# A change to a kernel

A Trainium2 kernel in Tile. Each change is traced through the code before it is run; then its result is given, and at the end why.

## The inputs

From the reference program:

~~~python
kernel_name = 'mk_conv_attn_hybrid_d4_conv_nchw256_e68af1'
~~~

The reference program's inputs, by name, type and shape:

~~~text
x: float32 [4, 256, 32, 32]
L0_conv_norm_g: float32 [256]
L0_conv_norm_b: float32 [256]
L0_conv_in_w: float32 [772, 256]
L0_conv_conv_w: float32 [512, 4]
L0_conv_conv_b: float32 [512]
L0_conv_dt_bias: float32 [4]
L0_conv_A_log: float32 [4]
L0_conv_Dp: float32 [4]
L0_conv_rms_w: float32 [256]
L0_conv_out_w: float32 [256, 256]
L0_conv_se1_w: float32 [64, 256]
L0_conv_se1_b: float32 [64]
L0_conv_se2_w: float32 [256, 64]
L0_conv_se2_b: float32 [256]
L1_conv_g_w: float32 [1, 256]
L1_conv_g_b: float32 [1]
L1_conv_theta_w: float32 [1, 256]
L1_conv_theta_b: float32 [1]
L1_conv_phi_w: float32 [1, 256]
L1_conv_phi_b: float32 [1]
L1_conv_w_w: float32 [256, 1]
L1_conv_w_b: float32 [256]
L1_conv_bn_gamma: float32 [256]
L1_conv_bn_beta: float32 [256]
L2_attn_Wq: float32 [256, 256]
L2_attn_bq: float32 [256]
L2_attn_Wk: float32 [256, 256]
L2_attn_bk: float32 [256]
L2_attn_Wv: float32 [256, 256]
L2_attn_bv: float32 [256]
L2_ffn_Wg: float32 [256, 8]
L2_ffn_bg: float32 [8]
L2_ffn_W1: float32 [8, 256, 1024]
L2_ffn_b1: float32 [8, 1024]
L2_ffn_W2: float32 [8, 1024, 256]
L2_ffn_b2: float32 [8, 256]
L3_attn_W_qk: float32 [2, 256, 256]
L3_attn_b_qk: float32 [2, 256]
L3_attn_W_v: float32 [256, 256]
L3_attn_b_v: float32 [256]
L3_attn_gamma: float32 [256]
L3_attn_beta: float32 [256]
L3_ffn_U_i: float32 [256, 256]
L3_ffn_V_i: float32 [256, 256]
L3_ffn_b_i: float32 [256]
L3_ffn_U_f: float32 [256, 256]
L3_ffn_V_f: float32 [256, 256]
L3_ffn_b_f: float32 [256]
L3_ffn_U_c: float32 [256, 256]
L3_ffn_V_c: float32 [256, 256]
L3_ffn_b_c: float32 [256]
L3_ffn_U_o: float32 [256, 256]
L3_ffn_V_o: float32 [256, 256]
L3_ffn_b_o: float32 [256]
~~~

## The kernel

This version passes the check below. Parts that the changes do not touch are left out, as marked.

~~~python
from contextlib import ExitStack
from types import SimpleNamespace
import concourse.bass as bass
import concourse.tile as tile
from concourse import mybir
from concourse._compat import with_exitstack
from concourse.masks import make_identity, make_lower_triangular, make_upper_triangular
F32 = mybir.dt.float32
AF = mybir.ActivationFunctionType
ALU = mybir.AluOpType
AX = mybir.AxisListType
PSUM = bass.MemoryType.PSUM
P = 128
B = 4
L = 1024
T = B * L
D = 256
C = D // P
W = 512
NBLK = T // W
BPI = L // W
NT = T // P
TPI = L // P
TPB = W // P
EPS = 1e-5
NH = 4
HD = 64
NXBC = 4
DCONV = 4
NSE = 64
E = 8
HID = 1024
NHC = HID // P
NG = 3
NJ = 4
COLS = {
    "norm_g": 2, "norm_b": 2, "conv_w": 16, "conv_b": 4, "rms_w": 2, "se1_b": 1, "se2_b": 2,
    "g_w": 2, "theta_w": 2, "phi_w": 2, "w_w": 2, "w_b": 2, "bn_gamma": 2, "bn_beta": 2,
    "bq": 2, "bk": 2, "b1": 64, "b_qk": 4, "gamma": 2, "beta": 2,
}
ROWS = {
# ... lines 42 to 44 left out
NCOL = sum(COLS.values())
NROW = sum(ROWS.values())
NW = {"w_l0": 260 + 512 + 256 + 64, "w_l2": 768 + 8, "w_l3": 768, "w_u": 768, "w_v": 768}
ZDT = D + NH
def _bc(ap, axis, n):
    a = ap.unsqueeze(axis)
    shape = list(a.shape)
    shape[axis] = n
    return a.to_broadcast(shape)
def _setup(s):
    nc = s.nc
    s.x = s.const.tile([P, C, B, L], F32, name="x")
# ... lines 57 to 59 left out
    s.xt = s.x.rearrange("p c b l -> p c (b l)")
    cols = s.const.tile([P, NCOL], F32, name="cols")
    nc.scalar.dma_start(cols, s.d["cols"])
    rows = s.const.tile([P, NROW], F32, name="rows")
    nc.scalar.dma_start(rows, s.d["rows"].to_broadcast([P, NROW]))
    s.col, s.row = {}, {}
    for held, sizes, src in ((s.col, COLS, cols), (s.row, ROWS, rows)):
        at = 0
# ... lines 68 to 70 left out
    s.ident = s.const.tile([P, P], F32, name="ident")
    make_identity(nc, s.ident)
    s.upper = s.const.tile([P, P], F32, name="upper")
    make_upper_triangular(nc, s.upper, diag=True)
    s.lower = s.const.tile([P, P], F32, name="lower")
    make_lower_triangular(nc, s.lower, diag=False)
    s.ones = s.const.tile([P, P], F32, name="ones")
    nc.vector.memset(s.ones, 1.0)
    s.avg = s.const.tile([P, P], F32, name="avg")
    nc.vector.memset(s.avg, 1.0 / D)
    s.avg_row = s.const.tile([P, 2 * NBLK - 1], F32, name="avg_row")
    nc.vector.memset(s.avg_row, 0.0)
    nc.vector.memset(s.avg_row[:, NBLK - 1 : NBLK], 1.0 / D)
    s.spread = s.const.tile([NBLK, NBLK, P], F32, name="spread")
    nc.vector.tensor_copy(s.spread, _bc(s.ident[:NBLK, :NBLK], 2, P))
    s.rank = s.const.tile([P, E], F32, name="rank")
    for e in range(E):
        nc.vector.memset(s.rank[:, e : e + 1], float(E - e))
    s.eps = s.const.tile([P, 1], F32, name="eps")
    nc.vector.memset(s.eps, EPS)
def _weights(s, name):
    w = s.wpool.tile([P, C, NW[name]], F32, name=name, tag="w")
    s.nc.scalar.dma_start(w, s.d[name].rearrange("(k p) n -> p k n", p=P))
    return w
def _layernorm(s, u, block=None):
    block = block or (lambda i: u[:, :, bass.ts(i, W)])
    nc = s.nc
    with ExitStack() as ctx:
        pool = ctx.enter_context(s.tc.tile_pool(name="ln", bufs=2))
        ps = ctx.enter_context(s.tc.tile_pool(name="ln_ps", bufs=2, space=PSUM))
        ps1 = ctx.enter_context(s.tc.tile_pool(name="ln_ps1", bufs=1, space=PSUM))
        var = ps1.tile([NBLK, W], F32, name="var")
        for i in range(NBLK):
            t = bass.ts(i, W)
            mean = ps.tile([P, W], F32, name="mean")
            for k in range(C):
                nc.tensor.matmul(mean, s.avg, s.xt[:, k, t], start=k == 0, stop=k == C - 1)
            nc.vector.tensor_sub(block(i), s.xt[:, :, t], _bc(mean, 1, C))
            sq = pool.tile([P, C, W], F32, name="sq")
            nc.scalar.activation(sq, block(i), AF.Square)
            for k in range(C):
                nc.tensor.matmul(
                    var,
                    s.avg_row[:, NBLK - 1 - i : 2 * NBLK - 1 - i],
                    sq[:, k, :],
                    start=i == 0 and k == 0,
                    stop=i == NBLK - 1 and k == C - 1,
                )
        std = pool.tile([NBLK, W], F32, name="std", bufs=1)
        nc.scalar.activation(std, var, AF.Sqrt, bias=s.eps[:NBLK])
        rstd = pool.tile([NBLK, W], F32, name="rstd", bufs=1)
        nc.vector.reciprocal(rstd, std)
        for i in range(NBLK):
            wide = ps.tile([P, W], F32, name="wide")
            nc.tensor.matmul(wide, s.spread[:, i, :], rstd, start=True, stop=True)
            nc.vector.tensor_mul(block(i), block(i), _bc(wide, 1, C))
def _layer0(s):
# ... lines 128 to 131 left out
    with ExitStack() as ctx:
        keep = ctx.enter_context(tc.tile_pool(name="l0_keep", bufs=1))
        se2 = keep.tile([NSE, D], F32, name="se2")
        nc.scalar.dma_start(se2, s.d["w_se2"])
        xbc = keep.tile([P, NXBC, B, DCONV - 1 + L], F32, name="xbc")
        nc.gpsimd.memset(xbc[:, :, :, : DCONV - 1], 0.0)
        zs = keep.tile([P, NT, D], F32, name="zs")
        dtr = keep.tile([P, NT, NH], F32, name="dtr")
        with ExitStack() as proj:
            upool = proj.enter_context(tc.tile_pool(name="l0_u", bufs=1))
            u = upool.tile([P, C, T], F32, name="u")
# ... lines 143 to 148 left out
            ps = proj.enter_context(tc.tile_pool(name="l0_ps", bufs=4, space=PSUM))
            for i in range(NBLK):
                b, t0 = divmod(i * W, L)
                for m in range(NXBC):
                    px = ps.tile([P, W], F32, name="px")
# ... lines 154 to 163 left out
                for n in range(i * TPB, (i + 1) * TPB):
                    pz = ps.tile([P, ZDT], F32, name="pz")
# ... lines 166 to 172 left out
        with tc.tile_pool(name="l0_conv", bufs=2) as pool:
            for b in range(B):
                for m in range(NXBC):
                    acc = pool.tile([P, L], F32, name="acc")
# ... lines 177 to 187 left out
        dt, decay, total, tail = _decays(s, keep, dtr)
        _scan(s, xbc, zs, dt, decay, total, tail)
        _out_and_se(s, zs, w_out, w_se1, se2)
def _decays(s, keep, dtr):
    nc, tc = s.nc, s.tc
    shape = [P, NT, NH]
    dt = keep.tile(shape, F32, name="dt")
    a = keep.tile(shape, F32, name="a")
    head = keep.tile(shape, F32, name="head")
    total = keep.tile(shape, F32, name="total")
    tail = keep.tile(shape, F32, name="tail")
    with ExitStack() as ctx:
        pool = ctx.enter_context(tc.tile_pool(name="dec", bufs=1))
        ps = ctx.enter_context(tc.tile_pool(name="dec_ps", bufs=3, space=PSUM))
        e = pool.tile(shape, F32, name="e")
        nc.vector.scalar_tensor_tensor(e, dtr, -1.0, dtr, ALU.mult, ALU.max)
        nc.scalar.activation(e, e, AF.Exp, scale=-1.0)
        e1 = pool.tile(shape, F32, name="e1")
        nc.vector.tensor_scalar_add(e1, e, 1.0)
        num = pool.tile(shape, F32, name="num")
        nc.scalar.activation(num, e1, AF.Ln)
        none = pool.tile(shape, F32, name="none")
        nc.vector.tensor_single_scalar(none, e1, 1.0, ALU.is_equal)
        nc.vector.tensor_add(num, num, none)
        den = pool.tile(shape, F32, name="den")
# ... lines 213 to 217 left out
        na = pool.tile([P, NH], F32, name="na")
        nc.scalar.activation(na, s.row["A_log"], AF.Exp)
        nc.vector.scalar_tensor_tensor(a, dt, -1.0, _bc(na, 1, NT), ALU.mult, ALU.mult)
        flat = a.rearrange("p n h -> p (n h)")
        for mat, dst in ((s.upper, head), (s.ones, total), (s.lower, tail)):
            p = ps.tile([P, NT * NH], F32, name="p")
# ... lines 224 to 227 left out
def _scan(s, xbc, zs, dt, decay, total, tail):
# ... lines 229 to 231 left out
    with ExitStack() as ctx:
        keep = ctx.enter_context(tc.tile_pool(name="ssm_state", bufs=1))
        pool = ctx.enter_context(tc.tile_pool(name="ssm", bufs=2))
        ps = ctx.enter_context(tc.tile_pool(name="ssm_ps", bufs=2, space=PSUM))
        states = [keep.tile([P, NH, HD], F32, name=f"state{b}") for b in range(B)]
        for c in range(TPI):
            t = slice(off + c * P, off + (c + 1) * P)
            for b in range(B):
# ... lines 240 to 242 left out
                ptr = ps.tile([P, 4, P], F32, name="ptr")
# ... lines 244 to 246 left out
                xb = pool.tile([P, 3, P], F32, name="xb")
                nc.scalar.copy(xb, ptr[:, :3, :])
                gm = pool.tile([P, P], F32, name="gm")
                nc.vector.tensor_mul(gm, ptr[:, 3, :], s.upper)
                xh = xb[:, :2, :].rearrange("p c (h d) -> p (c h) d", d=HD)
                au = pool.tile([P, NH, P], F32, name="au")
                nc.gpsimd.tensor_mul(au, _bc(s.upper, 1, NH), _bc(a[:, n, :], 2, P))
                pd = ps.tile([P, NH, P], F32, name="pd")
                nc.tensor.matmul(pd, s.lower, au, start=True, stop=True)
                m_h = pool.tile([P, NH, P], F32, name="m_h")
                nc.scalar.activation(m_h, pd, AF.Exp)
                nc.vector.tensor_mul(m_h, m_h, _bc(gm, 1, NH))
                xdt = pool.tile([P, NH, HD], F32, name="xdt")
                nc.gpsimd.tensor_mul(xdt, xh, _bc(dt[:, n, :], 2, HD))
                py = ps.tile([P, NH, HD], F32, name="py")
                for h in range(NH):
                    nc.tensor.matmul(py[:, h, :], m_h[:, h, :], xdt[:, h, :], start=True, stop=True)
                y = pool.tile([P, NH, HD], F32, name="y")
                nc.gpsimd.tensor_mul(y, xh, _bc(s.row["Dp"], 2, HD))
                nc.vector.tensor_add(y, y, py)
                xw = pool.tile([P, NH, HD], F32, name="xw")
                nc.gpsimd.tensor_mul(xw, xh, _bc(tail[:, n, :], 2, HD))
                pst = ps.tile([P, 2, NH, HD], F32, name="pst")
                if c > 0:
                    nc.tensor.matmul(pst[:, 0], cT, state, start=True, stop=True)
                    y_in = pool.tile([P, NH, HD], F32, name="y_in")
# ... lines 273 to 282 left out
def _out_and_se(s, y, w_out, w_se1, se2):
    nc, tc = s.nc, s.tc
    with ExitStack() as ctx:
        keep = ctx.enter_context(tc.tile_pool(name="out_keep", bufs=1))
        pool = ctx.enter_context(tc.tile_pool(name="out", bufs=2))
        ps = ctx.enter_context(tc.tile_pool(name="out_ps", bufs=2, space=PSUM))
        ss = keep.tile([P, NT], F32, name="ss")
        for n in range(NT):
            sq = pool.tile([P, D], F32, name="sq")
            nc.scalar.activation(sq, y[:, n, :], AF.Square, accum_out=ss[:, n : n + 1])
        rstd = keep.tile([P, NT], F32, name="rstd")
        nc.scalar.activation(rstd, ss, AF.Sqrt, bias=s.eps, scale=1.0 / D)
        nc.vector.reciprocal(rstd, rstd)
        o = keep.tile([P, C, T], F32, name="o")
        part = keep.tile([P, C, NBLK], F32, name="part")
        for i in range(NBLK):
            yT = pool.tile([P, C, W], F32, name="yT")
            for n in range(i * TPB, (i + 1) * TPB):
                nc.vector.tensor_scalar_mul(y[:, n, :], y[:, n, :], rstd[:, n : n + 1])
            for k in range(C):
                pt = ps.tile([P, TPB, P], F32, name="pt")
# ... lines 304 to 308 left out
            for m in range(C):
                po = ps.tile([P, W], F32, name="po")
# ... lines 311 to 317 left out
        pooled = keep.tile([P, C, B], F32, name="pooled")
# ... lines 319 to 322 left out
        p1 = ps.tile([NSE, B], F32, name="p1", bufs=1)
        for k in range(C):
            nc.tensor.matmul(p1, w_se1[:, k, :], pooled[:, k, :], start=k == 0, stop=k == C - 1)
        hdn = keep.tile([NSE, B], F32, name="hdn")
        nc.scalar.activation(hdn, p1, AF.Relu, bias=s.col["se1_b"][:NSE])
        for m in range(C):
            p2 = ps.tile([P, B], F32, name="p2", bufs=1)
            nc.tensor.matmul(p2, se2[:, bass.ts(m, P)], hdn, start=True, stop=True)
            att = pool.tile([P, B], F32, name="att")
# ... lines 332 to 337 left out
def _layer1(s):
    nc, tc = s.nc, s.tc
    with ExitStack() as ctx:
        keep = ctx.enter_context(tc.tile_pool(name="l1_keep", bufs=1))
        pool = ctx.enter_context(tc.tile_pool(name="l1", bufs=2))
        ps = ctx.enter_context(tc.tile_pool(name="l1_ps", bufs=2, space=PSUM))
        wide = {}
        for name in ("theta", "phi", "g"):
            wide[name] = keep.tile([P, C, P], F32, name=f"{name}_wide")
# ... lines 347 to 350 left out
        y = keep.tile([P, B, L], F32, name="y")
        dot = keep.tile([P, NBLK], F32, name="dot")
        for i in range(NBLK):
            b, t0 = divmod(i * W, L)
            p = {}
            for name in ("theta", "phi", "g"):
                p[name] = ps.tile([P, W], F32, name=f"p_{name}")
# ... lines 358 to 365 left out
            phi = pool.tile([P, W], F32, name="phi")
# ... lines 367 to 370 left out
        dots = keep.tile([P, B], F32, name="dots")
# ... lines 372 to 376 left out
        for c in range(C):
            wy = pool.tile([P, NBLK, W], F32, name="wy")
# ... lines 379 to 389 left out
def _batchnorm(s, pool, v, gamma):
    nc = s.nc
    n = v.shape[1]
    stats = pool.tile([P, n, nc.vector.BN_STATS_DIM], F32, name=f"bn_stats{n}")
    for i in range(n):
        nc.vector.bn_stats(stats[:, i, :], v[:, i, :])
    mv = pool.tile([P, 2], F32, name=f"bn_mv{n}")
    nc.vector.bn_aggr(mv, stats.rearrange("p n d -> p (n d)"))
    scale = pool.tile([P, 1], F32, name=f"bn_scale{n}")
# ... lines 399 to 402 left out
def _layer2_attention(s):
    nc, tc = s.nc, s.tc
    w = _weights(s, "w_l2")
    s.w_gate = w[:, :, 768:776]
    scale = D**-0.5
    with ExitStack() as ctx:
        keep = ctx.enter_context(tc.tile_pool(name="l2_keep", bufs=1))
        u = keep.tile([P, C, T], F32, name="u")
        _layernorm(s, u)
        pool = ctx.enter_context(tc.tile_pool(name="l2", bufs=2))
        small = ctx.enter_context(tc.tile_pool(name="l2_small", bufs=4))
        ps = ctx.enter_context(tc.tile_pool(name="l2_ps", bufs=2, space=PSUM))
        for b in range(B):
            qk = pool.tile([P, 2, C, L], F32, name="qk")
            for j, bias in enumerate(("bq", "bk")):
                for m in range(C):
                    for i in range(BPI):
                        p = ps.tile([P, W], F32, name="p_mm")
# ... lines 421 to 430 left out
            v = pool.tile([P, TPI, D], F32, name="v")
            for n in range(TPI):
                p = ps.tile([P, W], F32, name="p_mm")
# ... lines 434 to 439 left out
            for i in range(BPI):
                prT = pool.tile([P, TPI, W], F32, name="prT")
                for j in range(TPB):
                    q0 = i * W + j * P
                    p_s = ps.tile([P, BPI, W], F32, name="p_s")
# ... lines 445 to 450 left out
                    top = small.tile([P, 1], F32, name="top")
                    nc.vector.tensor_reduce(top, p_s, AX.XY, ALU.max)
                    nc.vector.tensor_scalar_mul(top, top, -scale)
                    pr = pool.tile([P, L], F32, name="pr")
                    total = small.tile([P, 1], F32, name="total")
# ... lines 456 to 461 left out
                    for g in range(TPI // TPB):
                        p_t = ps.tile([P, TPB, P], F32, name="p_t")
# ... lines 464 to 472 left out
                for m in range(C):
                    p = ps.tile([P, W], F32, name="p_mm")
# ... lines 475 to 481 left out
def _route(s, keep, u):
    nc, tc = s.nc, s.tc
    gate = keep.tile([P, NT, E], F32, name="gate")
    with ExitStack() as ctx:
        pool = ctx.enter_context(tc.tile_pool(name="route", bufs=1))
        ps = ctx.enter_context(tc.tile_pool(name="route_ps", bufs=1, space=PSUM))
        pl = ps.tile([P, NT, E], F32, name="pl")
        for n in range(NT):
            for k in range(C):
                nc.tensor.matmul(
                    pl[:, n, :], u[:, k, bass.ts(n, P)], s.w_gate[:, k, :],
                    start=k == 0, stop=k == C - 1,
                )
        lg = pool.tile([P, NT, E], F32, name="lg")
        nc.vector.tensor_add(lg, pl, _bc(s.row["bg"], 1, NT))
        tops, picks = [], []
        for i in range(2):
            top = pool.tile([P, NT], F32, name=f"top{i}")
            nc.vector.tensor_reduce(top, lg, AX.X, ALU.max)
            pick = pool.tile([P, NT, E], F32, name=f"pick{i}")
            nc.vector.tensor_tensor(pick, lg, _bc(top, 2, E), ALU.is_equal)
            nc.vector.tensor_mul(pick, pick, _bc(s.rank, 1, NT))
            first = pool.tile([P, NT], F32, name=f"first{i}")
            nc.vector.tensor_reduce(first, pick, AX.X, ALU.max)
            nc.vector.tensor_tensor(pick, pick, _bc(first, 2, E), ALU.is_equal)
            if i == 0:
                nc.vector.scalar_tensor_tensor(lg, pick, -3.0e38, lg, ALU.mult, ALU.add)
            tops.append(top)
            picks.append(pick)
        second = pool.tile([P, NT], F32, name="second")
        nc.vector.tensor_sub(second, tops[1], tops[0])
        nc.scalar.activation(second, second, AF.Exp)
        first = pool.tile([P, NT], F32, name="first")
        nc.vector.tensor_scalar_add(first, second, 1.0)
        nc.vector.reciprocal(first, first)
        nc.vector.tensor_mul(second, second, first)
        nc.vector.tensor_mul(gate, picks[0], _bc(first, 2, E))
        nc.vector.tensor_mul(picks[1], picks[1], _bc(second, 2, E))
        nc.vector.tensor_add(gate, gate, picks[1])
    return gate
def _layer2_experts(s):
    nc, tc = s.nc, s.tc
    with ExitStack() as ctx:
        keep = ctx.enter_context(tc.tile_pool(name="moe_keep", bufs=1))
        wp = ctx.enter_context(tc.tile_pool(name="moe_w", bufs=2))
        b2 = keep.tile([E, D], F32, name="b2")
        nc.scalar.dma_start(b2, s.d["b2"])
        def load(e):
            w1 = wp.tile([P, C, HID], F32, name="w1")
            nc.sync.dma_start(w1, s.d["w1"][e].rearrange("(k p) n -> p k n", p=P))
            w2 = wp.tile([P, NHC, D], F32, name="w2")
            nc.sync.dma_start(w2, s.d["w2"][e].rearrange("(k p) n -> p k n", p=P))
            return w1, w2
        held = load(0)
        u = keep.tile([P, C, T], F32, name="u")
        acc = keep.tile([P, NT, D], F32, name="acc")
        _layernorm(s, u)
        gate = _route(s, keep, u)
        with ExitStack() as body:
            hp = body.enter_context(tc.tile_pool(name="moe_h", bufs=2))
            ps = body.enter_context(tc.tile_pool(name="moe_ps", bufs=4, space=PSUM))
            for e in range(E):
                w1, w2 = held
                if e + 1 < E:
                    held = load(e + 1)
                for i in range(NBLK):
                    hT = hp.tile([P, NHC, W], F32, name="hT")
                    for m in range(NHC):
                        ph = ps.tile([P, W], F32, name="ph")
                        for k in range(C):
                            nc.tensor.matmul(
                                ph, w1[:, k, bass.ts(m, P)], u[:, k, bass.ts(i, W)],
                                start=k == 0, stop=k == C - 1,
                            )
                        nc.scalar.activation(
                            hT[:, m, :], ph, AF.Gelu,
                            bias=s.col["b1"][:, e * NHC + m : e * NHC + m + 1],
                        )
                    for j in range(TPB):
                        n = i * TPB + j
                        po = ps.tile([P, D], F32, name="po")
                        for m in range(NHC):
                            nc.tensor.matmul(
                                po, hT[:, m, bass.ts(j, P)], w2[:, m, :],
                                start=m == 0, stop=m == NHC - 1,
                            )
                        g = gate[:, n, e : e + 1]
                        if e == 0:
                            nc.vector.tensor_scalar_mul(acc[:, n, :], po, g)
                        else:
                            nc.vector.scalar_tensor_tensor(
                                acc[:, n, :], po, g, acc[:, n, :], ALU.mult, ALU.add
                            )
        with ExitStack() as tail:
            pool = tail.enter_context(tc.tile_pool(name="moe_t", bufs=2))
            ps = tail.enter_context(tc.tile_pool(name="moe_t_ps", bufs=2, space=PSUM))
            for i in range(NBLK):
                pg = ps.tile([E, TPB, P], F32, name="pg")
                for j in range(TPB):
                    nc.tensor.transpose(pg[:, j, :], gate[:, i * TPB + j, :], s.ident)
                gT = pool.tile([E, W], F32, name="gT")
                nc.scalar.copy(gT, pg.rearrange("e j q -> e (j q)"))
                for m in range(C):
                    p = ps.tile([P, W], F32, name="p")
                    nc.tensor.matmul(p, b2[:, bass.ts(m, P)], gT, start=True, stop=False)
                    for j in range(TPB):
                        nc.tensor.matmul(
                            p[:, bass.ts(j, P)], acc[:, i * TPB + j, bass.ts(m, P)], s.ident,
                            start=False, stop=j == TPB - 1,
                        )
                    xs = s.xt[:, m, bass.ts(i, W)]
                    nc.vector.tensor_add(xs, xs, p)
def _layer3_attention(s):
    nc, tc = s.nc, s.tc
    w = _weights(s, "w_l3")
    with ExitStack() as ctx:
        keep = ctx.enter_context(tc.tile_pool(name="l3_keep", bufs=1))
        u = keep.tile([P, C, T], F32, name="u")
        _layernorm(s, u)
        q = keep.tile([P, C, T], F32, name="q")
        lam = keep.tile([P, C, B, D], F32, name="lam")
        with ExitStack() as body:
            pool = body.enter_context(tc.tile_pool(name="l3", bufs=2))
            ps = body.enter_context(tc.tile_pool(name="l3_ps", bufs=2, space=PSUM))
            ps1 = body.enter_context(tc.tile_pool(name="l3_ps1", bufs=1, space=PSUM))
            for b in range(B):
                key = pool.tile([P, C, L], F32, name="key")
                for j in range(2):
                    for m in range(C):
                        for i in range(BPI):
                            t = slice(b * L + i * W, b * L + (i + 1) * W)
                            p = ps.tile([P, W], F32, name="p_mm")
# ... lines 614 to 622 left out
                top = pool.tile([P, C], F32, name="top")
                nc.vector.tensor_reduce(top, key, AX.X, ALU.max, negate=True)
                total = pool.tile([P, C], F32, name="total")
# ... lines 626 to 633 left out
                pl = [ps1.tile([P, D], F32, name=f"p_lam{m}") for m in range(C)]
                for n in range(TPI):
                    p_k = ps.tile([P, C, P], F32, name="p_k")
                    for m in range(C):
                        nc.tensor.transpose(p_k[:, m, :], key[:, m, bass.ts(n, P)], s.ident)
                    kt = pool.tile([P, C, P], F32, name="kt")
                    nc.scalar.copy(kt, p_k)
                    p_v = ps.tile([P, D], F32, name="p_v")
# ... lines 642 to 646 left out
                    v = pool.tile([P, D], F32, name="v")
# ... lines 648 to 652 left out
        pool = ctx.enter_context(tc.tile_pool(name="l3_bn", bufs=2))
        ps = ctx.enter_context(tc.tile_pool(name="l3_bn_ps", bufs=4, space=PSUM))
# ... lines 655 to 658 left out
            nc.vector.tensor_scalar_add(v, v, s.col["beta"][:, m : m + 1])
        for b in range(B):
            for i in range(BPI):
                t = slice(b * L + i * W, b * L + (i + 1) * W)
                for m in range(C):
                    p = ps.tile([P, W], F32, name="p_o")
# ... lines 665 to 670 left out
def _layer3_lstm(s):
# ... lines 672 to 674 left out
    S = C * B
    Q = NG * C * 32
    SB = P // B
    with ExitStack() as ctx:
        keep = ctx.enter_context(tc.tile_pool(name="lstm_keep", bufs=1))
        xg = keep.tile([P, L // SB, NJ * Q], F32, name="xg")
        bias = s.row["b_lstm"]
# ... lines 682 to 685 left out
        with ExitStack() as proj:
            upool = proj.enter_context(tc.tile_pool(name="lstm_u", bufs=1))
            u = upool.tile([P, C, T], F32, name="u")
            ub = u.rearrange("p c (l b) -> p c b l", b=B)
            _layernorm(s, u, lambda i: ub[:, :, i // BPI, i % BPI * W : (i % BPI + 1) * W])
            ps = proj.enter_context(tc.tile_pool(name="lstm_u_ps", bufs=4, space=PSUM))
            for i in range(L // SB):
                for n in range(2):
                    cols = slice(n * 2 * Q, (n + 1) * 2 * Q)
                    p = ps.tile([P, 2 * Q], F32, name="p")
# ... lines 696 to 701 left out
        hp = ctx.enter_context(tc.tile_pool(name="lstm_h", bufs=1))
        pool = ctx.enter_context(tc.tile_pool(name="lstm", bufs=3))
        ps = ctx.enter_context(tc.tile_pool(name="lstm_ps", bufs=1, space=PSUM))
        hs = hp.tile([P, L, S], F32, name="hs")
        parts = [slice(0, 2 * C * 32), slice(2 * C * 32, Q)]
        pre = [
            [ps.tile([P, v.stop - v.start], F32, name=f"pre{i}{n}") for n, v in enumerate(parts)]
            for i in range(2)
        ]
        tri = [hp.tile([P, 52], F32, name=f"tri{i}") for i in range(2)]
# ... lines 712 to 717 left out
        def inject(t):
            i, r = divmod(t, SB)
            for p, v in zip(pre[t % 2], parts):
                for j in range(NJ):
                    nc.tensor.matmul(
                        p[32 * j : 32 * j + B, :], s.ident[:, r * B : (r + 1) * B],
                        xg[:, i, j * Q + v.start : j * Q + v.stop], start=True, stop=t == 0,
                    )
        inject(0)
        for t in range(L):
# ... lines 728 to 739 left out
            col = pool.tile([P, 2 * C, 32], F32, name="col")
# ... lines 741 to 747 left out
            row = pool.tile([P, C * 32], F32, name="row")
            nc.scalar.activation(row, pre[t % 2][1], AF.Tanh)
            scan = pool.tile([P, 3 * S], F32, name="scan")
# ... lines 751 to 754 left out
            tc_ = pool.tile([P, S], F32, name="tc_")
            nc.scalar.activation(tc_, cell, AF.Tanh)
            gate = pool.tile([P, C, 32], F32, name="gate")
# ... lines 758 to 773 left out
def _store(s):
    for b in range(B):
        for c in range(C):
            s.nc.sync.dma_start(s.out[b, c * P : (c + 1) * P, :], s.x[:, c, b, :])
PHASES = [
# ... lines 779 to 782 left out
def conv_attn_hybrid_kernel(ctx: ExitStack, tc: tile.TileContext, d: dict, out: bass.AP):
    s = SimpleNamespace(tc=tc, nc=tc.nc, d=d, out=out)
    s.const = ctx.enter_context(tc.tile_pool(name="const", bufs=1))
    s.wpool = ctx.enter_context(tc.tile_pool(name="weights", bufs=2))
    for phase in PHASES:
        phase(s)
def _layout(inputs):
    import numpy as np
    i = {k: np.asarray(v) for k, v in inputs.items()}
    l0, l1, l2 = (
        {k[len(p) :]: v for k, v in i.items() if k.startswith(p)}
        for p in ("L0_conv_", "L1_conv_", "L2_attn_")
    )
    moe, l3, lstm = (
        {k[len(p) :]: v for k, v in i.items() if k.startswith(p)}
        for p in ("L2_ffn_", "L3_attn_", "L3_ffn_")
    )
    def chunks(v):
        return v.reshape(-1, P).T
    def gates(name):
        v = np.stack([lstm[f"{name}_{g}"].reshape(-1, C, NJ, 32) for g in ("c", "i", "o")])
        return v.transpose(1, 3, 0, 2, 4).reshape(v.shape[1], -1)
    se1_b = np.zeros((P, 1), l0["se1_b"].dtype)
    se1_b[:NSE, 0] = l0["se1_b"]
    cols = {
# ... lines 808 to 811 left out
        "bq": chunks(l2["bq"]), "bk": chunks(l2["bk"]), "b1": chunks(moe["b1"]),
        **{k: chunks(l3[k]) for k in ("b_qk", "gamma", "beta")},
    }
    rows = {
        **{k: l0[k] for k in ("dt_bias", "A_log", "Dp")},
        **{k: l1[k] for k in ("g_b", "theta_b", "phi_b")},
        "bv": l2["bv"], "bg": moe["bg"], "b_v": l3["b_v"],
        "b_lstm": gates("b")[0],
    }
    in_w = l0["in_w"].T
    arrays = {
# ... lines 823 to 830 left out
        "w1": moe["W1"], "w2": moe["W2"], "b2": moe["b2"],
# ... lines 832 to 836 left out
def kernel(**inputs):
# ... lines 838 to 841 left out
    for name, a in _layout(inputs).items():
        arrays[f"in_{name}_dram"] = a
        d[name] = nc.dram_tensor(
            f"in_{name}_dram", a.shape, mybir.dt.from_np(a.dtype), kind="ExternalInput"
        ).ap()
    out = nc.dram_tensor("out_0_dram", (B, D, L), F32, kind="ExternalOutput").ap()
# ... lines 848 to 852 left out
~~~

## The check

Each version is built for the chip and then run in the instruction-level simulator with its race detector on. The run must end, and the outputs must be finite and agree with the reference within bounds. A version can fail by a data race, a semaphore race, a deadlock, NaN or inf, wrong values, a read of memory that it has not written, or a refusal by the build. The simulator fills memory that was never written with NaN and refuses most reads of bytes that still belong to an earlier tile. Tile gives a tile its slot at its first write; tiles of one tag take their slots in the order in which the code first writes them, while other ready work may be reordered; a deadlock over slots is found when the kernel is built.

## Change 1, to the kernel above

~~~diff
--- before.py
+++ after.py
@@ -6,10 +6,12 @@
 from concourse._compat import with_exitstack
 from concourse.masks import make_identity, make_lower_triangular, make_upper_triangular
 F32 = mybir.dt.float32
+I32 = mybir.dt.int32
 AF = mybir.ActivationFunctionType
 ALU = mybir.AluOpType
 AX = mybir.AxisListType
 PSUM = bass.MemoryType.PSUM
+DRAM = bass.MemoryType.DRAM
 P = 128
 B = 4
 L = 1024
@@ -31,12 +33,17 @@
 E = 8
 HID = 1024
 NHC = HID // P
+TW = 256
+TILES = (2 * T + E * (TW - 1)) // TW
+ROW = 272
+NMOE = C * HID + NHC * D + NHC + D
+ROUTES = 2
 NG = 3
 NJ = 4
 COLS = {
     "norm_g": 2, "norm_b": 2, "conv_w": 16, "conv_b": 4, "rms_w": 2, "se1_b": 1, "se2_b": 2,
     "g_w": 2, "theta_w": 2, "phi_w": 2, "w_w": 2, "w_b": 2, "bn_gamma": 2, "bn_beta": 2,
-    "bq": 2, "bk": 2, "b1": 64, "b_qk": 4, "gamma": 2, "beta": 2,
+    "bq": 2, "bk": 2, "b_qk": 4, "gamma": 2, "beta": 2,
 }
 ROWS = {
     "dt_bias": 4, "A_log": 4, "Dp": 4, "g_b": 1, "theta_b": 1, "phi_b": 1,
@@ -479,118 +486,288 @@
                         )
                     xs = s.x[:, m, b, bass.ts(i, W)]
                     nc.vector.tensor_add(xs, xs, p)
-def _route(s, keep, u):
-    nc, tc = s.nc, s.tc
-    gate = keep.tile([P, NT, E], F32, name="gate")
-    with ExitStack() as ctx:
-        pool = ctx.enter_context(tc.tile_pool(name="route", bufs=1))
-        ps = ctx.enter_context(tc.tile_pool(name="route_ps", bufs=1, space=PSUM))
-        pl = ps.tile([P, NT, E], F32, name="pl")
-        for n in range(NT):
-            for k in range(C):
-                nc.tensor.matmul(
-                    pl[:, n, :], u[:, k, bass.ts(n, P)], s.w_gate[:, k, :],
-                    start=k == 0, stop=k == C - 1,
-                )
-        lg = pool.tile([P, NT, E], F32, name="lg")
-        nc.vector.tensor_add(lg, pl, _bc(s.row["bg"], 1, NT))
-        tops, picks = [], []
-        for i in range(2):
-            top = pool.tile([P, NT], F32, name=f"top{i}")
-            nc.vector.tensor_reduce(top, lg, AX.X, ALU.max)
-            pick = pool.tile([P, NT, E], F32, name=f"pick{i}")
-            nc.vector.tensor_tensor(pick, lg, _bc(top, 2, E), ALU.is_equal)
-            nc.vector.tensor_mul(pick, pick, _bc(s.rank, 1, NT))
-            first = pool.tile([P, NT], F32, name=f"first{i}")
-            nc.vector.tensor_reduce(first, pick, AX.X, ALU.max)
-            nc.vector.tensor_tensor(pick, pick, _bc(first, 2, E), ALU.is_equal)
-            if i == 0:
-                nc.vector.scalar_tensor_tensor(lg, pick, -3.0e38, lg, ALU.mult, ALU.add)
-            tops.append(top)
-            picks.append(pick)
-        second = pool.tile([P, NT], F32, name="second")
-        nc.vector.tensor_sub(second, tops[1], tops[0])
-        nc.scalar.activation(second, second, AF.Exp)
-        first = pool.tile([P, NT], F32, name="first")
-        nc.vector.tensor_scalar_add(first, second, 1.0)
-        nc.vector.reciprocal(first, first)
-        nc.vector.tensor_mul(second, second, first)
-        nc.vector.tensor_mul(gate, picks[0], _bc(first, 2, E))
-        nc.vector.tensor_mul(picks[1], picks[1], _bc(second, 2, E))
-        nc.vector.tensor_add(gate, gate, picks[1])
-    return gate
 def _layer2_experts(s):
     nc, tc = s.nc, s.tc
     with ExitStack() as ctx:
+        dram = ctx.enter_context(tc.tile_pool(name="moe_dram", bufs=1, space=DRAM))
+        order = dram.tile([E * T, ROW], F32, name="order")
+        acc = dram.tile([T + TW, D], F32, name="acc")
         keep = ctx.enter_context(tc.tile_pool(name="moe_keep", bufs=1))
-        wp = ctx.enter_context(tc.tile_pool(name="moe_w", bufs=2))
-        b2 = keep.tile([E, D], F32, name="b2")
-        nc.scalar.dma_start(b2, s.d["b2"])
-        def load(e):
-            w1 = wp.tile([P, C, HID], F32, name="w1")
-            nc.sync.dma_start(w1, s.d["w1"][e].rearrange("(k p) n -> p k n", p=P))
-            w2 = wp.tile([P, NHC, D], F32, name="w2")
-            nc.sync.dma_start(w2, s.d["w2"][e].rearrange("(k p) n -> p k n", p=P))
-            return w1, w2
-        held = load(0)
-        u = keep.tile([P, C, T], F32, name="u")
-        acc = keep.tile([P, NT, D], F32, name="acc")
-        _layernorm(s, u)
-        gate = _route(s, keep, u)
-        with ExitStack() as body:
-            hp = body.enter_context(tc.tile_pool(name="moe_h", bufs=2))
-            ps = body.enter_context(tc.tile_pool(name="moe_ps", bufs=4, space=PSUM))
-            for e in range(E):
-                w1, w2 = held
-                if e + 1 < E:
-                    held = load(e + 1)
-                for i in range(NBLK):
-                    hT = hp.tile([P, NHC, W], F32, name="hT")
-                    for m in range(NHC):
-                        ph = ps.tile([P, W], F32, name="ph")
-                        for k in range(C):
-                            nc.tensor.matmul(
-                                ph, w1[:, k, bass.ts(m, P)], u[:, k, bass.ts(i, W)],
-                                start=k == 0, stop=k == C - 1,
-                            )
-                        nc.scalar.activation(
-                            hT[:, m, :], ph, AF.Gelu,
-                            bias=s.col["b1"][:, e * NHC + m : e * NHC + m + 1],
-                        )
-                    for j in range(TPB):
-                        n = i * TPB + j
-                        po = ps.tile([P, D], F32, name="po")
-                        for m in range(NHC):
-                            nc.tensor.matmul(
-                                po, hT[:, m, bass.ts(j, P)], w2[:, m, :],
-                                start=m == 0, stop=m == NHC - 1,
-                            )
-                        g = gate[:, n, e : e + 1]
-                        if e == 0:
-                            nc.vector.tensor_scalar_mul(acc[:, n, :], po, g)
-                        else:
-                            nc.vector.scalar_tensor_tensor(
-                                acc[:, n, :], po, g, acc[:, n, :], ALU.mult, ALU.add
-                            )
+        plan = _dispatch(s, keep, order, acc)
+        _expert_tiles(s, order, acc, plan)
         with ExitStack() as tail:
             pool = tail.enter_context(tc.tile_pool(name="moe_t", bufs=2))
-            ps = tail.enter_context(tc.tile_pool(name="moe_t_ps", bufs=2, space=PSUM))
+            ps = tail.enter_context(tc.tile_pool(name="moe_t_ps", bufs=4, space=PSUM))
             for i in range(NBLK):
-                pg = ps.tile([E, TPB, P], F32, name="pg")
-                for j in range(TPB):
-                    nc.tensor.transpose(pg[:, j, :], gate[:, i * TPB + j, :], s.ident)
-                gT = pool.tile([E, W], F32, name="gT")
-                nc.scalar.copy(gT, pg.rearrange("e j q -> e (j q)"))
+                rows = pool.tile([P, TPB, D], F32, name="rows")
+                nc.sync.dma_start(
+                    rows, acc[i * W : (i + 1) * W, :].rearrange("(j p) d -> p j d", p=P)
+                )
                 for m in range(C):
                     p = ps.tile([P, W], F32, name="p")
-                    nc.tensor.matmul(p, b2[:, bass.ts(m, P)], gT, start=True, stop=False)
                     for j in range(TPB):
-                        nc.tensor.matmul(
-                            p[:, bass.ts(j, P)], acc[:, i * TPB + j, bass.ts(m, P)], s.ident,
-                            start=False, stop=j == TPB - 1,
+                        nc.tensor.transpose(
+                            p[:, bass.ts(j, P)], rows[:, j, bass.ts(m, P)], s.ident
                         )
-                    xs = s.xt[:, m, bass.ts(i, W)]
-                    nc.vector.tensor_add(xs, xs, p)
+                    dst = s.xt[:, m, bass.ts(i, W)]
+                    if m % 2:
+                        nc.vector.tensor_copy(dst, p)
+                    else:
+                        nc.scalar.copy(dst, p)
+def _dispatch(s, keep, order, acc):
+    nc, tc = s.nc, s.tc
+    GT = NT // ROUTES
+    with ExitStack() as ctx:
+        const = ctx.enter_context(tc.tile_pool(name="disp_const", bufs=1))
+        pool = ctx.enter_context(tc.tile_pool(name="disp", bufs=2))
+        one = ctx.enter_context(tc.tile_pool(name="disp_one", bufs=1))
+        ps = ctx.enter_context(tc.tile_pool(name="disp_ps", bufs=4, space=PSUM))
+        ps1 = ctx.enter_context(tc.tile_pool(name="disp_ps1", bufs=1, space=PSUM))
+        wide = const.tile([P, C, D + E], F32, name="wide")
+        nc.vector.memset(wide, 0.0)
+        for k in range(C):
+            nc.vector.tensor_copy(wide[:, k, bass.ts(k, P)], s.ident)
+        p_w = ps1.tile([P, E], F32, name="p_w")
+        for k in range(C):
+            nc.tensor.matmul(p_w, s.avg, s.w_gate[:, k, :], start=k == 0, stop=k == C - 1)
+        nc.vector.tensor_sub(wide[:, :, D:], s.w_gate, _bc(p_w, 1, C))
+        token = const.tile([P, NT, 1], F32, name="token")
+        nc.gpsimd.iota(
+            token, pattern=[[P, NT], [1, 1]], base=0, channel_multiplier=1,
+            allow_small_or_imprecise_dtypes=True,
+        )
+        start = const.tile([P, E], F32, name="start")
+        nc.gpsimd.iota(
+            start, pattern=[[T, E]], base=-1, channel_multiplier=0,
+            allow_small_or_imprecise_dtypes=True,
+        )
+        onward = const.tile([P, E, GT], F32, name="onward")
+        nc.vector.memset(onward, 1.0)
+        nc.vector.memset(onward[:, :, 0:1], 0.0)
+        carry = start
+        for g in range(ROUTES):
+            raw = pool.tile([P, GT, D + E], F32, name="raw")
+            row = pool.tile([P, GT, ROW], F32, name="row")
+            mv = pool.tile([P, GT, 2], F32, name="mv")
+            for j in range(GT):
+                n = g * GT + j
+                p = ps.tile([P, D + E], F32, name="p")
+                for k in range(C):
+                    nc.tensor.matmul(
+                        p, s.xt[:, k, bass.ts(n, P)], wide[:, k, :], start=k == 0, stop=k == C - 1
+                    )
+                nc.scalar.copy(raw[:, j, :], p)
+                nc.sync.dma_start(acc[bass.ts(n, P), :], raw[:, j, :D])
+                stats = pool.tile([P, nc.vector.BN_STATS_DIM], F32, name="stats", bufs=4)
+                nc.vector.bn_stats(stats, raw[:, j, :D])
+                nc.vector.bn_aggr(mv[:, j, :], stats)
+            rstd = pool.tile([P, GT], F32, name="rstd")
+            nc.scalar.activation(rstd, mv[:, :, 1], AF.Sqrt, bias=s.eps)
+            nc.vector.reciprocal(rstd, rstd)
+            lg = pool.tile([P, GT, E], F32, name="lg")
+            nc.vector.tensor_mul(lg, raw[:, :, D:], _bc(rstd, 2, E))
+            nc.vector.tensor_add(lg, lg, _bc(s.row["bg"], 1, GT))
+            picks = _choose(s, one, lg, row[:, :, D : D + E])
+            both = pool.tile([P, GT, E], F32, name="both")
+            nc.vector.tensor_add(both, picks[0], picks[1])
+            flat = both.rearrange("p n e -> p (n e)")
+            p_c = ps1.tile([P, 2, GT, E], F32, name="p_c")
+            for i, mat in enumerate((s.upper, s.ones)):
+                nc.tensor.matmul(
+                    p_c[:, i].rearrange("p n e -> p (n e)"), mat, flat, start=True, stop=True
+                )
+            total = pool.tile([P, E, GT], F32, name="total")
+            nc.vector.tensor_copy(total, p_c[:, 1].rearrange("p n e -> p e n"))
+            upto = pool.tile([P, E, GT], F32, name="upto")
+            nc.vector.tensor_copy(upto, total)
+            nc.vector.tensor_add(upto[:, :, 0], upto[:, :, 0], carry)
+            incl = pool.tile([P, E, GT], F32, name="incl")
+            nc.vector.tensor_tensor_scan(
+                incl.rearrange("p e n -> p (e n)"), onward.rearrange("p e n -> p (e n)"),
+                upto.rearrange("p e n -> p (e n)"), 0.0, ALU.mult, ALU.add,
+            )
+            nc.vector.tensor_sub(total, incl, total)
+            place = pool.tile([P, GT, E], F32, name="place")
+            nc.vector.tensor_add(place, p_c[:, 0], total.rearrange("p e n -> p n e"))
+            carry = keep.tile([P, E], F32, name=f"carry{g}")
+            nc.vector.tensor_copy(carry, incl[:, :, GT - 1])
+            at = pool.tile([P, 2, GT], I32, name="at")
+            for i in range(2):
+                mine = pool.tile([P, GT, E], F32, name="mine")
+                nc.vector.tensor_mul(mine, picks[i], place)
+                where = pool.tile([P, GT], F32, name="where")
+                nc.vector.tensor_reduce(where, mine, AX.X, ALU.add)
+                nc.vector.tensor_copy(at[:, i, :], where)
+            nc.vector.tensor_copy(row[:, :, D + E : D + E + 1], token[:, bass.ts(g, GT), :])
+            for j in range(GT):
+                nc.vector.tensor_scalar(
+                    row[:, j, :D], raw[:, j, :D], mv[:, j, 0:1], rstd[:, j : j + 1],
+                    ALU.subtract, ALU.mult,
+                )
+                for i in range(2):
+                    nc.gpsimd.indirect_dma_start(
+                        out=order, out_offset=bass.IndirectOffsetOnAxis(at[:, i, j : j + 1], 0),
+                        in_=row[:, j, :], in_offset=None,
+                    )
+        return _plan(s, keep, one, start, carry)
+def _choose(s, pool, lg, gate):
+    nc = s.nc
+    n = lg.shape[1]
+    tops, picks = [], []
+    for i in range(2):
+        top = pool.tile([P, n], F32, name=f"top{i}")
+        nc.vector.tensor_reduce(top, lg, AX.X, ALU.max)
+        pick = pool.tile([P, n, E], F32, name=f"pick{i}")
+        nc.vector.tensor_tensor(pick, lg, _bc(top, 2, E), ALU.is_equal)
+        nc.vector.tensor_mul(pick, pick, _bc(s.rank, 1, n))
+        first = pool.tile([P, n], F32, name=f"first{i}")
+        nc.vector.tensor_reduce(first, pick, AX.X, ALU.max)
+        nc.vector.tensor_tensor(pick, pick, _bc(first, 2, E), ALU.is_equal)
+        if i == 0:
+            nc.vector.scalar_tensor_tensor(lg, pick, -3.0e38, lg, ALU.mult, ALU.add)
+        tops.append(top)
+        picks.append(pick)
+    second = pool.tile([P, n], F32, name="second")
+    nc.vector.tensor_sub(second, tops[1], tops[0])
+    nc.scalar.activation(second, second, AF.Exp)
+    first = pool.tile([P, n], F32, name="first")
+    nc.vector.tensor_scalar_add(first, second, 1.0)
+    nc.vector.reciprocal(first, first)
+    nc.vector.tensor_mul(second, second, first)
+    other = pool.tile([P, n, E], F32, name="other")
+    nc.vector.tensor_mul(gate, picks[0], _bc(first, 2, E))
+    nc.vector.tensor_mul(other, picks[1], _bc(second, 2, E))
+    nc.vector.tensor_add(gate, gate, other)
+    return picks
+def _plan(s, keep, pool, start, carry):
+    nc = s.nc
+    SUB = TW // P
+    const = {}
+    for name, shape, pattern, base, by_part in (
+        ("e", [P, 1, E], [[1, E]], 0, 0),
+        ("tile", [P, TILES, 1], [[1, TILES]], 0, 0),
+        ("edge", [P, 1, T // TW], [[TW, T // TW]], 0, 0),
+        ("slot", [P, 1, SUB], [[P, SUB]], 0, 1),
+    ):
+        const[name] = pool.tile(shape, F32, name=f"c_{name}")
+        nc.gpsimd.iota(
+            const[name].rearrange("p a b -> p (a b)"), pattern=pattern, base=base,
+            channel_multiplier=by_part, allow_small_or_imprecise_dtypes=True,
+        )
+    def new(name, *shape, dtype=F32, pool=pool):
+        return pool.tile([P, *shape], dtype, name=name)
+    count = new("count", E)
+    nc.vector.tensor_sub(count, carry, start)
+    over = new("over", E, T // TW)
+    nc.vector.tensor_tensor(
+        over, _bc(count, 2, T // TW), const["edge"].to_broadcast([P, E, T // TW]), ALU.is_gt
+    )
+    tiles = new("tiles", E)
+    nc.vector.tensor_reduce(tiles, over, AX.X, ALU.add)
+    end = new("end", E)
+    nc.vector.tensor_tensor_scan(end, s.ones[:, :E], tiles, 0.0, ALU.mult, ALU.add)
+    begin = new("begin", E)
+    nc.vector.tensor_sub(begin, end, tiles)
+    by_tile = const["tile"].to_broadcast([P, TILES, E])
+    past = new("past", TILES, E)
+    nc.vector.tensor_tensor(past, _bc(end, 1, TILES), by_tile, ALU.is_le)
+    expert = new("expert", TILES)
+    nc.vector.tensor_reduce(expert, past, AX.X, ALU.add)
+    nc.vector.tensor_scalar_min(expert, expert, float(E - 1))
+    own = new("own", TILES, E, pool=keep)
+    nc.vector.tensor_tensor(
+        own, const["e"].to_broadcast([P, TILES, E]), _bc(expert, 2, E), ALU.is_equal
+    )
+    def of_expert(name, v):
+        mine = new(f"{name}_mine", TILES, E)
+        nc.vector.tensor_mul(mine, own, _bc(v, 1, TILES))
+        out = new(name, TILES)
+        nc.vector.tensor_reduce(out, mine, AX.X, ALU.add)
+        return out
+    nth = of_expert("first_tile", begin)
+    nc.vector.tensor_sub(nth, const["tile"].rearrange("p t o -> p (t o)"), nth)
+    left = of_expert("left", count)
+    nc.vector.scalar_tensor_tensor(left, nth, -float(TW), left, ALU.mult, ALU.add)
+    nc.vector.tensor_scalar_min(nth, nth, float(T // TW - 1))
+    row0 = new("row0", TILES)
+    nc.vector.scalar_tensor_tensor(row0, expert, float(T // TW), nth, ALU.mult, ALU.add)
+    shape = [P, TILES, SUB]
+    slot = const["slot"].to_broadcast(shape)
+    rows = new("rows", TILES, SUB, dtype=I32, pool=keep)
+    nc.vector.scalar_tensor_tensor(rows, _bc(row0, 2, SUB), float(TW), slot, ALU.mult, ALU.add)
+    weights = new("weights", TILES, dtype=I32, pool=keep)
+    nc.vector.scalar_tensor_tensor(
+        weights, expert, float(P), const["slot"][:, :, 0].to_broadcast([P, TILES]),
+        ALU.mult, ALU.add,
+    )
+    holds = new("holds", TILES, SUB, pool=keep)
+    nc.vector.tensor_tensor(holds, slot, _bc(left, 2, SUB), ALU.is_lt)
+    spare = new("spare", TILES, SUB, pool=keep)
+    nc.vector.tensor_scalar(spare, slot, float(T), None, ALU.add)
+    gone = new("gone", TILES, SUB)
+    nc.vector.tensor_mul(gone, spare, holds)
+    nc.vector.tensor_sub(spare, spare, gone)
+    return SimpleNamespace(rows=rows, weights=weights, own=own, holds=holds, spare=spare)
+def _expert_tiles(s, order, acc, plan):
+    nc, tc = s.nc, s.tc
+    SUB = TW // P
+    with ExitStack() as ctx:
+        wp = ctx.enter_context(tc.tile_pool(name="moe_w", bufs=3))
+        pool = ctx.enter_context(tc.tile_pool(name="moe", bufs=2))
+        ps = ctx.enter_context(tc.tile_pool(name="moe_ps", bufs=2, space=PSUM))
+        for i in range(TILES):
+            wt = wp.tile([P, NMOE], F32, name="wt")
+            nc.gpsimd.indirect_dma_start(
+                out=wt, out_offset=None, in_=s.d["moe"],
+                in_offset=bass.IndirectOffsetOnAxis(plan.weights[:, i : i + 1], 0),
+            )
+            w1 = wt[:, : C * HID].rearrange("p (k n) -> p k n", k=C)
+            w2 = wt[:, C * HID : C * HID + NHC * D].rearrange("p (k n) -> p k n", k=NHC)
+            b1 = wt[:, NMOE - D - NHC : NMOE - D]
+            b2 = wt[:, NMOE - D :]
+            rows, xT = [], pool.tile([P, C, TW], F32, name="xT")
+            p_x = ps.tile([P, C, TW], F32, name="p_x", bufs=1)
+            for j in range(SUB):
+                r = pool.tile([P, ROW], F32, name=f"r{j}", bufs=3)
+                nc.gpsimd.indirect_dma_start(
+                    out=r, out_offset=None, in_=order,
+                    in_offset=bass.IndirectOffsetOnAxis(plan.rows[:, i, j : j + 1], 0),
+                )
+                for k in range(C):
+                    nc.tensor.transpose(p_x[:, k, bass.ts(j, P)], r[:, bass.ts(k, P)], s.ident)
+                rows.append(r)
+            nc.vector.tensor_copy(xT, p_x)
+            hT = pool.tile([P, NHC, TW], F32, name="hT")
+            for m in range(NHC):
+                ph = ps.tile([P, TW], F32, name="ph", bufs=3)
+                for k in range(C):
+                    nc.tensor.matmul(
+                        ph, w1[:, k, bass.ts(m, P)], xT[:, k, :], start=k == 0, stop=k == C - 1
+                    )
+                nc.scalar.activation(hT[:, m, :], ph, AF.Gelu, bias=b1[:, m : m + 1])
+            for j in range(SUB):
+                r = rows[j]
+                to = pool.tile([P, 1], I32, name="to", bufs=4)
+                at = pool.tile([P, 1], F32, name="at", bufs=4)
+                nc.vector.tensor_mul(at, r[:, D + E : D + E + 1], plan.holds[:, i, j : j + 1])
+                nc.vector.tensor_add(to, at, plan.spare[:, i, j : j + 1])
+                part = pool.tile([P, E], F32, name="part", bufs=4)
+                nc.vector.tensor_mul(part, r[:, D : D + E], plan.own[:, i, :])
+                g = pool.tile([P, 1], F32, name="g", bufs=4)
+                nc.vector.tensor_reduce(g, part, AX.X, ALU.add)
+                po = ps.tile([P, D], F32, name="po", bufs=2)
+                for m in range(NHC):
+                    nc.tensor.matmul(
+                        po, hT[:, m, bass.ts(j, P)], w2[:, m, :],
+                        start=m == 0, stop=m == NHC - 1,
+                    )
+                y = pool.tile([P, D], F32, name="y", bufs=4)
+                nc.vector.tensor_add(y, po, b2)
+                nc.vector.tensor_scalar_mul(y, y, g)
+                nc.gpsimd.indirect_dma_start(
+                    out=acc, out_offset=bass.IndirectOffsetOnAxis(to, 0),
+                    in_=y, in_offset=None, compute_op=ALU.add,
+                )
 def _layer3_attention(s):
     nc, tc = s.nc, s.tc
     w = _weights(s, "w_l3")
@@ -809,7 +986,7 @@
         "conv_w": l0["conv_w"].reshape(NXBC, P, DCONV).transpose(1, 0, 2).reshape(P, -1),
         "se1_b": se1_b,
         **{k: chunks(l1[k]) for k in ("g_w", "theta_w", "phi_w", "w_w", "w_b", "bn_gamma", "bn_beta")},
-        "bq": chunks(l2["bq"]), "bk": chunks(l2["bk"]), "b1": chunks(moe["b1"]),
+        "bq": chunks(l2["bq"]), "bk": chunks(l2["bk"]),
         **{k: chunks(l3[k]) for k in ("b_qk", "gamma", "beta")},
     }
     rows = {
@@ -828,7 +1005,15 @@
         ),
         "w_se2": l0["se2_w"].T,
         "w_l2": np.concatenate([l2["Wq"].T, l2["Wk"].T, l2["Wv"].T, moe["Wg"]], 1),
-        "w1": moe["W1"], "w2": moe["W2"], "b2": moe["b2"],
+        "moe": np.concatenate(
+            [
+                moe["W1"].reshape(E, C, P, HID).transpose(0, 2, 1, 3).reshape(E * P, -1),
+                moe["W2"].reshape(E, NHC, P, D).transpose(0, 2, 1, 3).reshape(E * P, -1),
+                moe["b1"].reshape(E, NHC, P).transpose(0, 2, 1).reshape(E * P, -1),
+                np.repeat(moe["b2"], P, axis=0),
+            ],
+            1,
+        ),
         "w_l3": np.concatenate([l3["W_qk"][0], l3["W_qk"][1], l3["W_v"]], 1),
         "w_u": gates("U"),
         "w_v": gates("V"),
~~~

### Trace

1. The diff, hunk by hunk.
 - Constants: `I32`, `DRAM`, `TW=256`, `TILES=(8192+2040)//256=39`, `ROW=272`, `NMOE=2048+2048+8+256=4360`, `ROUTES=2`; `b1` leaves `COLS`.
 - `_route` and the dense expert loop go. `_layer2_experts` now allocates DRAM tiles `order` [32768, 272] and `acc` [4352, 256], and its tail loads `acc` and transposes it into `s.xt`.
 - `_dispatch` is new: pools disp_const, disp (2), disp_one, PSUM disp_ps (4) and disp_ps1 (1); it scatters `row` into `order`.
 - `_choose` is the old top-2 on half the tokens. `_plan` makes index and mask tiles.
 - `_expert_tiles`: 39 trips of gathers, matmuls and an accumulating scatter to `acc`.
 - `_layout` drops `b1` from the columns and packs "moe" [1024, 4360].

2. Constants and packing. `b1` is now `wt[:, 4096:4104]`, `b2` is `wt[:, 4104:4360]`, and `moe` concatenates 2048, 2048, 8 and 256 columns in that order. Row `expert*128 + p` is what `weights` computes. Removing 64 columns from `cols` is matched on both sides in the dicts as printed. This agrees.

3. PSUM. In dispatch, `p` [P,264] is 1056 B, so 4 banks; `p_w` and `p_c` (2*16*8*4 = 1024 B) take 1 each, so 6 of 8. In experts, `p_x` is 2*256*4 = 2048 B, exactly one bank, `ph` 3 and `po` 2, also 6. The tail uses 4. Each fits.

4. Engines and operands. Does GpSimd touch PSUM? Its new work is iota and indirect DMAs, over SBUF and DRAM only. `tensor_add(place, p_c[:, 0], ...)` has a single PSUM input, as do `tensor_add(y, po, b2)` and `tensor_sub(wide[:, :, D:], s.w_gate, _bc(p_w, 1, C))`. The accumulate DMA is issued from GpSimd, where the Trainium skill's DMA page puts accumulation. No refusal is visible here.

5. Does `place` index correctly? `start` holds `e*4096 - 1`. `p_c[:,0]` is the inclusive prefix within one 128-token tile; `incl - total` is the exclusive sum over tiles plus the carry. `onward` is 0 at each expert's first column, so the scan restarts there. The first token of expert 0 gets -1 + 1 = 0; group 1 continues from `carry0`. The index is right, and an expert holds at most 4096 rows, so scatter indices stay below 32768. The two choices of a token differ in expert, and within one scatter each token has its own row.

6. What does each scatter read? `in_=row[:, j, :]` takes all 272 columns. Writers of `row`: `tensor_scalar` writes `row[:, j, :D]`, columns 0..255; `_choose` writes `row[:, :, D : D + E]`, 256..263; `tensor_copy` writes `row[:, :, D + E : D + E + 1]`, column 264. Columns 265..271 have no writer in either group, and `row` is never memset. At g=0, j=0, i=0 the DMA thus reads 7 floats per partition of a slot that no instruction of the tile wrote. It recurs at the last scatter, g=1, j=15, i=1. Do consumers use those columns? The gather brings them into `r`, but compute reads only `r[:, bass.ts(k, P)]`, `r[:, D:D+E]` and `r[:, D+E]`. So any NaN there stays outside the arithmetic, yet the read itself is real.

7. Which rows of `order` are written, and which read? Writes number 2*4096 = 8192. The expert loop gathers 39*256 = 9984 rows. For example, with count 1000 for an expert: `over` compares edges 0,256,512,768 below 1000, so 4 tiles, 1024 rows, 24 unwritten. Unused tiles at the end: `expert` is clipped to 7, `nth` to 15, so rows 7*4096+15*256 onward, unwritten unless expert 7 holds over 3840 tokens. At most 8192 distinct real rows exist, so at least 1792 gathered slots are padding on any routing; a repeated last tile of a full expert would be the only exception. No instruction fills `order` beforehand. Could masking protect these?

8. Follow a padding row. If the gather went through, `r` would hold whatever the DRAM tile had, NaN in this simulator. `at = r[:, 264] * holds` with holds 0 gives NaN*0 = NaN, not 0. Then `to = at + spare` is NaN cast to int32, so the destination index is not the intended `T + slot`. The mask closes only for finite contents. Likewise `part = r[:, 256:264] * own` and `g` become NaN, and `po` for that slot too. The mask therefore does not close the read; with NaN in `r` it would give a bad index for the scatter into `acc`.

9. `acc` itself: rows 0..4095 are written from `raw[:, j, :D]`, but rows 4096..4351, meant for the spares, have no writer. The accumulating DMA reads its destination before writing, so even a correct spare index reads unwritten DRAM. The tail loads only `acc[i*W:(i+1)*W]`, up to row 4095, so that sum alone would not reach the output.

10. Ordering. The scatters into `order` and the later gathers touch one Tile-managed tile, and so do the `acc` writes, the accumulations and the tail loads; the dependencies follow those accesses. The Trainium skill's DMA page warns that unordered accumulates lose additions; here successive ones go through the same tracked tile, so no race is shown. Slots: `wt` 3, `r{j}` 3, `to` 4, each written and consumed within a trip, and no cycle appears.

11. Omitted lines: parts of `_layout`, `_setup` and `kernel` are not printed; nothing above depends on them, since `row`, `order` and `acc` are allocated and used in printed lines.

12. Weighing. Space, operand rules, prefix arithmetic and dependencies hold. What does not hold is initialisation, on every schedule: first the scatter source columns 265..271, then the padding rows of `order`, then the spare rows of `acc`. The consequence down the line, if the reads went through, would be NaN and a meaningless scatter index. The earliest description is a read of never-written memory; NaN as the reported symptom is the nearest alternative. The forecast is a failure by reading unwritten memory.

Verdict before the run: it reads memory that it has not written, or goes out of bounds (chance of passing: 6 in 100).

### Result

The version read memory that it had not written, or went out of bounds.

~~~text
RuntimeError: Attempt to read data for sbuf tensor row_3705 (id: 516) accessed memory that's potentially conflicting with
  - qk_3047 (line 423, id: 455)
~~~

## Trying a fix

Step 6 found it: the scatter reads `row_3705` (id 516) over columns 265..271, unwritten there, whose bytes still belong to `qk_3047` (line 423, id 455). `ROW = 272` set it off. This repair writes those columns, and steps 7 to 9's `order` padding and `acc` spares.

~~~diff
--- before.py
+++ after.py
@@ -542,4 +542,13 @@
             allow_small_or_imprecise_dtypes=True,
         )
+        blank = const.tile([P, GT, ROW], F32, name="blank")
+        nc.vector.memset(blank, 0.0)
+        for i in range(E * T // (P * GT)):
+            nc.sync.dma_start(
+                order[bass.ts(i, P * GT), :].rearrange("(p j) d -> p j d", p=P), blank
+            )
+        nc.sync.dma_start(
+            acc[T : T + TW, :].rearrange("(p j) d -> p j d", p=P), blank[:, : TW // P, :D]
+        )
         onward = const.tile([P, E, GT], F32, name="onward")
         nc.vector.memset(onward, 1.0)
@@ -549,4 +558,5 @@
             raw = pool.tile([P, GT, D + E], F32, name="raw")
             row = pool.tile([P, GT, ROW], F32, name="row")
+            nc.vector.memset(row[:, :, D + E + 1 :], 0.0)
             mv = pool.tile([P, GT, 2], F32, name="mv")
             for j in range(GT):
~~~

Every column of `row` is now written before its scatter. Sixteen blank writes of 2048 rows cover all 32768 rows of `order`, and one covers the 256 spare rows of `acc`, so padding gives finite indices and adds zero. `blank` costs 17408 bytes per partition, which should fit beside `raw` and `row`. The remaining risk is a hidden fault in ordering the scatters into the DRAM tiles, or in the accumulating scatter; a pass is more likely. Chance of passing: 77 in 100.

The patched version passed the check.

The run confirms that the patched version passes the simulator check; it was not run on a chip. The added `memset` of columns 265 to 271 cures the refused read. The zero fills of `order` and the spare rows of `acc` were not tested alone, so no run shows whether they are needed; by the code, the multiply by `holds` would not mask a NaN in a padding row of `order`. `ROW = 272` stays, so seven zero columns still travel with each row, and the scatters must now come after the fills.

## Why change 1 failed

The check decides it: most reads of bytes that still belong to an earlier tile are refused, this DMA's among them, even when no arithmetic uses them. Before the change no padded row existed, and `e == 0` wrote `acc` outright.

On a chip the stale columns would only be copied into `order`; gathers bring them into `r`, but compute reads columns 0 to 264 only. That fault is the checker's alone.

The trace in hindsight. Step 6 decided it. Step 12's "never-written memory" is not what the message reports for these columns: it names bytes that still belong to an earlier tile.

Step 7 is false in "`nth` to 15, so rows 7*4096+15*256 onward": `tensor_scalar_min` only caps `nth`. With 1024 tokens per expert, 4 tiles each, tiles 32 to 38 get `nth` 4 to 10, thus tile starts 29696 to 31232, not 32512. They are still unwritten.

Steps 7 to 9 name second faults that the runs do not settle: the first run stopped at `row`, and the patched version zeroes `order` and the 256 spare rows of `acc` together with the `row` columns.

Step 10 rests on an assumption that Tile orders the indirect DMAs through the whole tile; no printed line shows it, but the patched version passed with the race detector on.

To carry over. When a buffer is padded beyond its fields and read whole, by a DMA or otherwise, list the columns each writer covers against the full width read, and do the same for gathered padding rows that a multiply by zero is meant to mask.
